# A change to a kernel

A Trainium2 kernel in raw Bass. Each change is traced through the code before it is run; then its result is given, and at the end why.

## The inputs

The reference program's inputs, by name, type and shape:

~~~text
x: float32 [32, 128, 128]
ctx_1024: float32 [32, 128, 128]
L0_xattn_Wq: float32 [128, 128]
L0_xattn_bq: float32 [128]
L0_xattn_Wk: float32 [128, 128]
L0_xattn_bk: float32 [128]
L0_xattn_Wv: float32 [128, 128]
L0_xattn_bv: float32 [128]
L0_xattn_Wo: float32 [128, 128]
L0_xattn_bo: float32 [128]
L0_ffn_Win: float32 [128, 64]
L0_ffn_bin_: float32 [64]
L0_ffn_W1: float32 [64, 16]
L0_ffn_b1: float32 [64, 16]
L0_ffn_W2: float32 [64, 16]
L0_ffn_b2: float32 [64]
L0_ffn_Wout: float32 [64, 128]
L0_ffn_bout: float32 [128]
L1_xattn_ln_gamma: float32 [128]
L1_xattn_ln_beta: float32 [128]
L1_xattn_w_q: float32 [128, 1024]
L1_xattn_w_kv: float32 [128, 2048]
L1_xattn_w_out: float32 [1024, 128]
L1_xattn_b_out: float32 [128]
L1_xattn_gate: float32 [1]
L1_ffn_Wg: float32 [128, 8]
L1_ffn_bg: float32 [8]
L1_ffn_W1: float32 [8, 128, 512]
L1_ffn_b1: float32 [8, 512]
L1_ffn_W2: float32 [8, 512, 128]
L1_ffn_b2: float32 [8, 128]
~~~

## The kernel

This version passes the check below. Parts that the changes do not touch are left out, as marked.

~~~python
from contextlib import ExitStack
import concourse.bass as bass
from concourse import mybir
F32 = mybir.dt.float32
F32R = mybir.dt.float32r
F16 = mybir.dt.float16
I32 = mybir.dt.int32
U32 = mybir.dt.uint32
ALU = mybir.AluOpType
ACT = mybir.ActivationFunctionType
AX_X = mybir.AxisListType.X
P = 128
B = 32
J = 4
G = B // J
N = J * P
TOPK = 32
BLANK = -3.0e38
M, INNER = 64, 16
HT = M * INNER // P
HEADS, DH = 16, 64
QUADS = HEADS // 4 * J
E, HID = 8, 512
HC = HID // P
LN_EPS = 1e-5
GATE_EPS = 1e-12
LEAD = 2
# ... lines 28 to 32 left out
        self.eng, self.sem, self.gone_by = eng, sem, gone_by
        self.base, self.n, self.i, self.per, self.first = 0, 0, 0, 0, 0
    def loop(self, i, first, per):
        self.base += self.n
        self.i, self.first, self.per, self.n = i, first, per, 0
# ... lines 38 to 41 left out
    def did(self, ins):
        ins.then_inc(self.sem, 1)
        self.n += 1
    def after(self):
        self.eng.wait_ge(self.sem, self.i * self.per + (self.base - self.first * self.per + self.n))
# ... lines 47 to 49 left out
def build(nc, t, out):
    with ExitStack() as ctx:
        def sb(name, shape, dt=F32):
            return ctx.enter_context(nc.sbuf_tensor(name, shape, dt))
        def sem(name):
            return ctx.enter_context(nc.semaphore(name))
        x_all = sb("x_all", [P, G, N])
# ... lines 57 to 61 left out
        x32 = sb("x32", [P, N])
        xhi = sb("xhi", [P, N], F32R)
        xlo = sb("xlo", [P, N], F32R)
# ... lines 65 to 68 left out
        hid = sb("hid", [P, 8, N])
        w0raw = sb("w0raw", [P, 4, P])
        w0T = sb("w0T", [P, 3, P])
        wvo = sb("wvo", [P, P])
        ctxA = hid[:, 0, :]
        qA = hid[:, 1, :]
        kA = hid[:, 2, :]
        vA = hid[:, 3, :]
# ... lines 77 to 84 left out
        boA = sb("boA", [P, P])
        boB = sb("boB", [P, P])
        boC = sb("boC", [P, P])
        bo_in = sb("bo_in", [P, 3, P])
        vrows = sb("vrows", [8, P])
        w1row = sb("w1row", [HT, P])
        b1row = sb("b1row", [HT, P])
        binrow = sb("binrow", [HT, P])
        w2row = sb("w2row", [HT, P])
        crow = sb("crow", [HT, P])
        moe_b1row = sb("moe_b1row", [E * HC, P])
        cols = sb("cols", [P, 64])
        VC, CC, W2C, B1C = 0, 8, 16, 24
        bcol = sb("bcol", [P, 2, P])
        win = sb("win", [P, M])
        w2o = sb("w2o", [P, HT, P])
        wout0 = sb("wout0", [M, P])
        wzhi = sb("wzhi", [P, HT * P], F32R)
        wzlo = sb("wzlo", [P, HT * P], F32R)
        gate = sb("gate", [P, 1])
        tgate = sb("tgate", [P, 1])
        mhi = sb("mhi", [P, HEADS * P], F32R)
        mlo = sb("mlo", [P, HEADS * P], F32R)
        vohi = sb("vohi", [P, HEADS * P], F32R)
        volo = sb("volo", [P, HEADS * P], F32R)
# ... lines 110 to 124 left out
        hhi, hlo = h16[:, 0, :, :], h16[:, 1, :, :]
        wg = sb("wg", [P, E])
        bg = sb("bg", [P, E])
        b2e = sb("b2e", [E, P])
# ... lines 129 to 143 left out
        zb = vp[:, :, :].rearrange("p j n -> p (j n)").rearrange("p (k n) -> p k n", n=N)
# ... lines 145 to 147 left out
        wq_raw = vflat[:, 0:1024]
        wkv_raw = vflat[:, 1024:3072]
        wo_raw = vflat[:, 3072:4096].rearrange("p (a n) -> p a n", n=P)
        qflat = qp[:, :, :].rearrange("p h n -> p (h n)")
        wT = [qflat[:, 1024 * k:1024 * (k + 1)].rearrange("p (a n) -> p a n", n=P) for k in range(3)]
        w1b = qflat[:, 3072:4096]
        wz32 = w2hi[:, :, :].rearrange("p a n -> p (a n)").bitcast(F32)[:, 0:1024]
        woutrep = w2lo[:, :, :].rearrange("p a n -> p (a n)").bitcast(F32)[:, 0:1024].rearrange("p (k n) -> p k n", n=P)
# ... lines 156 to 162 stand in the diff
        xb_ok = sem("xb_ok")
        ld_x = sem("ld_x")
        ld_ctx = sem("ld_ctx")
        ident_ok = sem("ident_ok")
        pool_own = sem("pool_own")
        pool_own2 = sem("pool_own2")
        dve_own = sem("dve_own")
        act_own = sem("act_own")
        gone_by = sem("gone_by")
        set_pe = sem("set_pe")
        set_act = sem("set_act")
        set_dve = sem("set_dve")
        xn_ok = sem("xn_ok")
        xn_turned = sem("xn_turned")
        x32_ok = sem("x32_ok")
        xsplit_ok = sem("xsplit_ok")
        ctx_turned = sem("ctx_turned")
        ctxA_ok = sem("ctxA_ok")
        x_done = [sem(f"x_done{p}") for p in range(3)]
        a_q, a_k, a_v, a_s, a_t, a_o = map(sem, ("a_q", "a_k", "a_v", "a_s", "a_t", "a_o"))
        a_qe, a_ke, a_ve, a_se, a_te = map(sem, ("a_qe", "a_ke", "a_ve", "a_se", "a_te"))
# ... lines 184 to 186 left out
        b_z, b_r, b_o = map(sem, ("b_z", "b_r", "b_o"))
# ... lines 188 to 192 left out
        d_hi = sem("d_hi")
        d_h = sem("d_h")
        d_l1, d_g, d_l2, d_comb, d_store = map(sem, ("d_l1", "d_g", "d_l2", "d_comb", "d_store"))
        SIGNALS = {
            "pe": (xn_turned, ctx_turned, a_q, a_k, a_v, a_s, a_t, a_o, b_z, b_o, c_fed, c_s, c_t, c_pv,
                   d_lg, d_gt, d_b2, d_l1, d_l2),
            "act": (x32_ok, ctxA_ok, a_qe, a_ke, a_ve, a_se, a_te, a_exp, b_r, c_qe, c_exp, c_te, d_ex, d_g, d_gte,
                    d_hi),
            "dve": (xn_ok, xsplit_ok, a_first, a_p, c_ve, c_max, c_norm, c_csplit, d_lgs, d_gate,
                    d_init, d_comb, d_h, *x_done),
            "pool": (c_c32, e_split, ctx_kept, xb_ok),
        }
# ... lines 205 to 211 stand in the diff
            return a[:, P * j:P * (j + 1)]
        def bank(b):
            return ps[:, b, :]
# ... lines 215 to 221 left out
                FEEDS += [("q", s, 0), ("q", s, 1)]
            FEEDS += [("v", s, 0)]
# ... lines 224 to 232 stand in the diff
        def _(sp):
# ... lines 234 to 242 stand in the diff
                sp.dma_start(ctx_raw[:, :].rearrange("p (j d) -> p j d", j=J),
                             c_v[:, bass.ds(i, 1), :, :].rearrange("t a j d -> t (a j) d")).then_inc(ld_ctx, 16)
            def load_expert(e):
                sp.wait_ge(e_split, LEAD + e)
                sp.sem_inc(gone_by, 1)
                sp.dma_start(w1_raw[:, :].unsqueeze(1),
                             t["L1_ffn_W1"].rearrange("e p h -> p e h")[:, bass.ds(e, 1), :]).then_inc(ld_e, 16)
                sp.dma_start(w2_raw[:, :, :],
                             t["L1_ffn_W2"].rearrange("e (c p) n -> p e c n", p=P)[:, bass.ds(e, 1), :, :]
# ... lines 252 to 301 stand in the diff
            with sp.Fori(0, G) as i:
                sp.wait_ge(d_comb, LEAD + E * i + E)
                sp.sem_inc(gone_by, 1)
# ... lines 305 to 312 stand in the diff
            pool.memset(ident[:, :], 0.0).then_inc(pool_own, 1)
            pool.iota(iota_i[:, :], pattern=[[1, E]], base=0, channel_multiplier=0).then_inc(pool_own, 1)
            pool.wait_ge(pool_own, 2)
# ... lines 316 to 321 stand in the diff
                pool.tensor_tensor(x, x, bias[:, :].unsqueeze(1).to_broadcast([P, J, P]), ALU.add).then_inc(xb_ok, 1)
            def keep_ctx(i):
                pool.wait_ge(ctxA_ok, LEAD + i + 1)
                pool.tensor_copy(grp(ctxT_all, i), ctxA).then_inc(ctx_kept, 1)
            def split_expert(e):
# ... lines 327 to 333 left out
                pool.tensor_scalar(raw2, raw2, float(W2SCALE), None, ALU.mult).then_inc(pool_own, 1)
                pool.wait_ge(pool_own, 3 * e + 4)
                pool.tensor_copy(w2, raw2).then_inc(pool_own, 1)
                pool.tensor_tensor(l, raw, w.bitcast(F32), ALU.subtract).then_inc(pool_own2, 1)
                pool.wait_ge(pool_own, 3 * e + 5)
                pool.tensor_tensor(l2, raw2, w2, ALU.subtract).then_inc(e_split, 1)
            def a_step(g):
# ... lines 341 to 347 stand in the diff
            a_step(0)
            with pool.Fori(0, G - 2) as i:
                a_step(i + 1)
                split_expert(i)
            add_bias(G - 1, 2 * G, boB)
# ... lines 353 to 358 left out
            with pool.Fori(0, G - 1) as i:
                add_bias(i, C_NORM + 1 + i, boC)
                for j in range(J):
                    pool.wait_ge(c_s, LEAD + QUADS * i + 4 * j + 4)
                    pool.tensor_copy(blk(c32, j), blk(grp(ctxT_all, i + 1), j)).then_inc(c_c32, 1)
            add_bias(G - 1, C_NORM + G, boC)
        @block.tensor
        def _(pe):
            start(pe, "pe")
            def turn(dst, src, n=P, mark=None):
                ins = pe.transpose(dst, src, ident[0:n, 0:n])
                if mark is not None:
                    ins.then_inc(mark, 1)
            def split_mm(dst, wh, wl, ah, al, mark=None):
                pe.matmul(dst, wh, ah, start=True, stop=False)
                pe.matmul(dst, wh, al, start=False, stop=False)
                ins = pe.matmul(dst, wl, ah, start=False, stop=True)
                if mark is not None:
                    ins.then_inc(mark, 1)
            def turn_x(n, *free):
                pe.wait_ge(xn_ok, LEAD + n + 1)
                pe.wait_ge(x32_ok, LEAD + n)
                for s, v in free:
                    pe.wait_ge(s, LEAD + v)
                for j in range(J):
                    turn(blk(bank(TURN), j), blk(xn, j), mark=xn_turned if j == J - 1 else None)
            def turn_ctx(i, x_count):
                pe.wait_ge(ld_ctx, 16 * i + 16)
# ... lines 387 to 440 stand in the diff
                    pe.wait_ge(x_done[B_PH], LEAD + i)
                for j in js:
                    for k in range(HT):
                        ins = pe.matmul(blk(bank(2), j), blk(zb[:, k, :], j), w2o[:, k, :],
# ... lines 445 to 483 stand in the diff
                    left, right = (wT[0], wT[1]) if s < 4 else (wT[2], wo_raw)
# ... lines 485 to 496 stand in the diff
                def feed_bank(f):
                    if f < 2:
# ... lines 499 to 507 left out
                def feed_q(f):
# ... lines 509 to 511 left out
                    for k in range(2):
                        h = 4 * (s % 4) + 2 * a + k
                        w = slice(P * h, P * (h + 1))
                        split_mm(b[:, N // 2 * k:N // 2 * (k + 1)], mhi[:, w], mlo[:, w], xhi[:, c], xlo[:, c],
                                 mark=c_fed if k else None)
# ... lines 517 to 571 left out
            def logits(n):
                pe.wait_ge(x32_ok, LEAD + D_NORM + n + 1)
# ... lines 574 to 576 left out
            def d_step(i, first=False, last=False):
                def layer1(e):
                    for c in range(HC):
                        if e == 0:
                            pe.wait_ge(d_g, LEAD + E * HC * i)
                        else:
                            pe.wait_ge(d_g, LEAD + E * HC * i + HC * (e - 1) + c + 1)
                        w = slice(HID * e + P * c, HID * e + P * (c + 1))
                        split_mm(bank(c), w1hi[:, w], w1lo[:, w], xhi[:, :], xlo[:, :], mark=d_l1)
                def layer2(e):
                    pe.wait_ge(d_h, LEAD + E * i + e + 1)
                    pe.wait_ge(d_comb, LEAD + E * i + e - 1)
                    for j in range(J):
                        for c in range(HC):
# ... lines 591 to 594 left out
                            ins = pe.matmul(dst, blk(hlo[:, k, :], j), w2hi[:, w, :], start=False, stop=(c == HC - 1))
                    ins.then_inc(d_l2, 1)
                pe.wait_ge(xsplit_ok, LEAD + 2 * G + i + 1)
                for s in range(E + 1):
                    if s < E:
# ... lines 600 to 606 stand in the diff
                        ins.then_inc(d_gt, 1)
                    if s == 4 and not last:
# ... lines 609 to 615 stand in the diff
                        ins.then_inc(d_b2, 1)
# ... lines 617 to 629 left out
        def _(act):
            start(act, "act")
            def empty_turn(n, aff, *freed):
                act.wait_ge(xn_turned, LEAD + n + 1)
                for s, v in freed:
                    act.wait_ge(s, LEAD + v)
                if aff:
                    act.activation(x32[:, :], bank(TURN), ACT.Identity, scale=cols[:, VC + 2:VC + 3],
                                   bias=cols[:, VC + 3:VC + 4]).then_inc(x32_ok, 1)
                else:
                    act.activation(x32[:, :], bank(TURN), ACT.Copy).then_inc(x32_ok, 1)
            def empty_ctx(g):
                act.wait_ge(ctx_turned, LEAD + g + 1)
                act.wait_ge(a_v, LEAD + g)
# ... lines 644 to 669 stand in the diff
                act.wait_ge(a_t, LEAD + g)
                for j in range(J):
                    ins = act.activation(blk(eA, j), blk(sA, j), ACT.Exp, bias=negA[:, j:j + 1])
                ins.then_inc(a_exp, 1)
            def a_turned(g):
                act.wait_ge(a_t, LEAD + g + 1)
                act.wait_ge(a_o, LEAD + g)
                act.activation(ptA, bank(6), ACT.Copy).then_inc(a_te, 1)
            def b_hidden(i, ks):
# ... lines 679 to 717 stand in the diff
            b_hidden(G - 1, range(HT))
            empty_turn(C_NORM, True, (b_z, HT * G), (xsplit_ok, G))
            def c_step(i, first=False, last=False, tail=False):
                for s in range(QUADS, QUADS + 3) if tail else range(QUADS):
                    for f, (kind, fs, a) in enumerate(FEEDS):
                        if fs == s and kind == "q":
                            h = 4 * (s % 4) + 2 * a
                            act.wait_ge(c_fed, LEAD + NF * i + f + 1)
                            act.activation(qp[:, h:h + 2, :].rearrange("p h n -> p (h n)"), bank(4 + f % 2),
                                           ACT.Copy).then_inc(c_qe, 1)
                    u = s - 1
                    if u < QUADS and (u >= 0 or not first):
# ... lines 730 to 732 left out
                        for a in range(4):
                            ins = act.activation(blk(pr[:, u % 4, :], a), blk(bank(u % 2), a), ACT.Exp, scale=-1.0,
                                                 bias=nmax[:, u % 4, a:a + 1], accum_out=psums[:, u % 4, a:a + 1])
                        ins.then_inc(c_exp, 1)
                    u = s - 3
                    if u < QUADS and (u >= 0 or not first):
# ... lines 739 to 741 left out
                        act.activation(pt[:, u % 2, :], bank(2 + u % 2), ACT.Copy).then_inc(c_te, 1)
# ... lines 743 to 752 left out
            def d_step(i, last):
                for e in range(E):
                    act.wait_ge(d_h, LEAD + E * i + e - 1)
                    for c in range(HC):
# ... lines 757 to 770 stand in the diff
                        gate_exp(i + 1)
# ... lines 772 to 774 left out
        def _(dve):
# ... lines 776 to 811 left out
            MOMENTS, RSTD, SCALE = 2 * J + 1, 11, J - 1
            NORM = MOMENTS + RSTD + SCALE
            def norm(src, n):
                moments(src)
                rstd()
                scale(src, n)
            def split_x(n):
                dve.wait_ge(x32_ok, LEAD + n + 1)
# ... lines 820 to 861 stand in the diff
                for r in range(TOPK // 8):
                    src = sA if r == 0 else work
                    for j in range(J):
                        own.did(dve.max(top8[:, r, j, :], blk(src, j)))
# ... lines 866 to 885 left out
            def a_update(g, xb_count):
                dve.wait_ge(a_o, LEAD + g + 1)
                dve.wait_ge(xb_ok, LEAD + xb_count)
                own.after()
                for j in range(J):
                    xj = blk(grp(x_all, g), j)
                    dve.scalar_tensor_tensor(xj, blk(bank(6), j), rA[:, j:j + 1], xj, ALU.mult,
                                             ALU.add).then_inc(x_done[A_PH], 1)
            def b_update(i, xb_count):
                dve.wait_ge(b_o, LEAD + i + 1)
                dve.wait_ge(xb_ok, LEAD + xb_count)
                x = grp(x_all, i)
                dve.tensor_tensor(x, x, bank(2), ALU.add).then_inc(x_done[B_PH], 1)
            def ab_step(i, more=True):
# ... lines 900 to 919 stand in the diff
            own.end_loop(G - 2)
            ab_step(G - 2, False)
            def split_ctx(src, j):
                own.did(dve.tensor_copy(blk(chi, j), src))
                own.after()
                dve.tensor_tensor(blk(clo, j), src, blk(chi, j).bitcast(F32), ALU.subtract).then_inc(c_csplit, 1)
# ... lines 926 to 936 left out
            def c_step(i, first=False, last=False, tail=False):
                nxt = None if tail else x_all[:, 0, :] if last else grp(x_all, i + 1)
                for s in range(QUADS, QUADS + 5) if tail else range(QUADS):
                    if s % 4 == 0 and (s >= 8 or not first):
# ... lines 941 to 945 left out
                        dve.tensor_tensor(xj, xj, bank(6)[:, 0:P], ALU.add).then_inc(x_done[C_PH], 1)
# ... lines 947 to 986 left out
            with dve.Fori(1, G - 1) as i:
                own.loop(i, 1, QUADS + 2 * NORM + 1 + 1 + J)
                c_step(i)
            own.end_loop(G - 2)
            c_step(G - 1, last=True)
# ... lines 992 to 999 stand in the diff
                dve.wait_ge(d_store, 16 * LEAD + 16 * i)
                dve.tensor_tensor(acc[:, :], grp(x_all, i), bank(6), ALU.add).then_inc(d_init, 1)
# ... lines 1002 to 1004 left out
            def gate_logits(n):
# ... lines 1006 to 1011 left out
                dve.tensor_tensor(lg[:, :, :], lg[:, :, :], bcast(lmax[:, :]), ALU.subtract).then_inc(d_lgs, 1)
# ... lines 1013 to 1048 left out
            def d_step(i, last):
                dve.wait_ge(d_gate, LEAD + i + 1)
                for s in range(1, E + 3):
# ... lines 1052 to 1058 left out
                    if s >= 3:
                        e = s - 3
                        dve.wait_ge(d_l2, LEAD + E * i + e + 1)
                        for j in range(J):
                            ins = dve.scalar_tensor_tensor(blk(acc, j), blk(bank(4 + e % 2), j), gw[:, j, e:e + 1],
# ... lines 1064 to 1079 left out
            gate_logits(0)
            gates(0)
# ... lines 1082 to 1088 stand in the diff
_INS = ['x', 'ctx_1024', 'L0_xattn_Wq', 'L0_xattn_bq', 'L0_xattn_Wk', 'L0_xattn_bk', 'L0_xattn_Wv', 'L0_xattn_bv',
        'L0_xattn_Wo', 'L0_xattn_bo', 'L0_ffn_Win', 'L0_ffn_bin_', 'L0_ffn_W1', 'L0_ffn_b1', 'L0_ffn_W2',
        'L0_ffn_b2', 'L0_ffn_Wout', 'L0_ffn_bout', 'L1_xattn_ln_gamma', 'L1_xattn_ln_beta', 'L1_xattn_w_q',
        'L1_xattn_w_kv', 'L1_xattn_w_out', 'L1_xattn_b_out', 'L1_xattn_gate', 'L1_ffn_Wg', 'L1_ffn_bg',
# ... lines 1093 to 1107 left out
~~~

## The check

Each version is built for the chip and then run in the instruction-level simulator with its race detector on. The run must end, and the outputs must be finite and agree with the reference within bounds. A version can fail by a data race, a semaphore race, a deadlock, NaN or inf, wrong values, a read of memory that it has not written, or a refusal by the build. The simulator fills memory that was never written with NaN and refuses most reads of bytes that still belong to an earlier tile. The race detector takes semaphore waits and drains, with what follows from them, as order. Queue order serves between TensorE's matmuls and transposes, except in the row-tile case below; on another engine it does not order a compute instruction's write after an earlier compute instruction's read, whatever the distance. It also counts as data races, when nothing orders them, two engines on one PSUM bank and 32-partition quadrant, reads included; two matmuls from different row tiles of one tiling mode into one bank and quadrant; and two Pool instructions in which different Q7 cores both read or both write the same 16 partitions, the cores being counted from each operand's start partition. A wait on an engine's compute instruction covers its earlier compute instructions. Most reads of SBUF or PSUM bytes last written under another tensor's name are refused, padding included.

## Change 1, to the kernel above

~~~diff
--- before.py
+++ after.py
@@ -156,7 +156,9 @@
         ps = ctx.enter_context(nc.psum_tensor("ps", [P, 8, N], F32))
         ld_w0 = sem("ld_w0")
         ld_rows = sem("ld_rows")
+        ld_small = sem("ld_small")
         ld_w = sem("ld_w")
+        ld_wo = sem("ld_wo")
         ld_e = sem("ld_e")
         e_split = sem("e_split")
         ctx_kept = sem("ctx_kept")
@@ -205,7 +207,7 @@
         def start(eng, who):
             for s in SIGNALS[who]:
                 eng.sem_inc(s, LEAD)
-        NW0, NROWS, NLW = 4, 23, 3
+        NW0, NROWS, NSMALL, NLW, NWO = 4, 14, 10, 3, P // INNER
         def grp(a, i):
             return a[:, bass.ds(i, 1), :].rearrange("p a n -> p (a n)")
         def blk(a, j):
@@ -224,9 +226,10 @@
         NF = len(FEEDS)
         def q_before(f):
             return sum(kind == "q" for kind, _, _ in FEEDS[:f])
-        SETUP_BANKS = (0, 1, 6)
+        SETUP_BANKS = (0, 1, 2)
         def four_heads(w, s):
             return w[:, :].rearrange("p (g a o n) -> p g a o n", g=2, a=4, o=2)[:, s % 4 // 2, :, s % 2, :]
+        Z_BANKS = (0, 1, 4)
         TURN = 7
         block = ctx.enter_context(nc.Block())
         @block.sync
@@ -234,9 +237,7 @@
             sp.sem_inc(d_store, 16 * LEAD)
             x_v = t["x"].rearrange("(g j) t d -> t g j d", j=J)
             c_v = t["ctx_1024"].rearrange("(g j) t d -> t g j d", j=J)
-            def load(i):
-                sp.dma_start(grp(x_all, i).rearrange("p (j d) -> p j d", j=J),
-                             x_v[:, bass.ds(i, 1), :, :].rearrange("t a j d -> t (a j) d")).then_inc(ld_x, 16)
+            def load_ctx(i):
                 if not isinstance(i, int):
                     sp.wait_ge(ctx_turned, LEAD + i)
                     sp.sem_inc(gone_by, 1)
@@ -252,50 +253,38 @@
                              .rearrange("p a c n -> p (a c) n")).then_inc(ld_e, 16)
                 sp.wait_ge(ld_e, 32 * e + 32)
                 sp.sem_inc(gone_by, 1)
-            load(0)
+            sp.dma_start(x_all[:, 0, :].rearrange("p (j d) -> p j d", j=J), x_v[:, 0, :, :]).then_inc(ld_x, 16)
             for k, name in enumerate(("L0_xattn_Wq", "L0_xattn_Wk", "L0_xattn_Wv", "L0_xattn_Wo")):
                 sp.dma_start(w0raw[:, k, :], t[name]).then_inc(ld_w0, 16)
+            load_ctx(0)
             def row(a):
                 return a.rearrange("(a n) -> a n", a=1)
-            n = 0
             for r, name in enumerate(("L0_xattn_bq", "L0_xattn_bk", "L1_xattn_ln_gamma", "L1_xattn_ln_beta",
                                       "L0_xattn_bv")):
                 sp.dma_start(vrows[r:r + 1, :], row(t[name])).then_inc(ld_rows, 16)
-                n += 1
             sp.dma_start(vrows[5:6, 0:M], row(t["L0_ffn_b2"])).then_inc(ld_rows, 16)
             sp.dma_start(vrows[5:6, M:P], row(t["L0_ffn_b2"])).then_inc(ld_rows, 16)
             for r in (6, 7):
                 sp.dma_start(vrows[r:r + 1, :], row(t["L0_xattn_bq"])).then_inc(ld_rows, 16)
-            n += 4
             flat = "(k q) h -> k (q h)"
             sp.dma_start(w1row[:, :], t["L0_ffn_W1"].rearrange(flat, k=HT)).then_inc(ld_rows, 16)
             sp.dma_start(b1row[:, :], t["L0_ffn_b1"].rearrange(flat, k=HT)).then_inc(ld_rows, 16)
             sp.dma_start(w2row[:, :], t["L0_ffn_W2"].rearrange(flat, k=HT)).then_inc(ld_rows, 16)
             sp.dma_start(binrow[:, 0:M // HT], t["L0_ffn_bin_"].rearrange("(k q) -> k q", k=HT)).then_inc(ld_rows, 16)
             sp.dma_start(moe_b1row[:, :], t["L1_ffn_b1"].rearrange("e (c p) -> (e c) p", p=P)).then_inc(ld_rows, 16)
-            for r, name in enumerate(("L0_xattn_bo", "L0_ffn_bout", "L1_xattn_b_out")):
-                sp.dma_start(bo_in[:, r, :], row(t[name]).to_broadcast([P, P])).then_inc(ld_rows, 16)
-            sp.dma_start(gate[:, :], row(t["L1_xattn_gate"]).to_broadcast([P, 1])).then_inc(ld_rows, 16)
-            sp.dma_start(bg[:, :], row(t["L1_ffn_bg"]).to_broadcast([P, E])).then_inc(ld_rows, 16)
-            sp.dma_start(wg[:, :], t["L1_ffn_Wg"]).then_inc(ld_rows, 16)
-            sp.dma_start(b2e[:, :], t["L1_ffn_b2"]).then_inc(ld_rows, 16)
-            sp.dma_start(win[:, :], t["L0_ffn_Win"]).then_inc(ld_rows, 16)
-            sp.dma_start(wout0[:, :], t["L0_ffn_Wout"]).then_inc(ld_rows, 16)
-            sp.dma_start(w1b, row(t["L0_ffn_W1"].rearrange("m h -> (m h)")).to_broadcast([P, M * INNER])).then_inc(ld_rows, 16)
-            n += 15
-            assert n + 0 == NROWS + 1, n
+            sp.dma_start(wq_raw, t["L1_xattn_w_q"]).then_inc(ld_w, 16)
+            sp.dma_start(wkv_raw, t["L1_xattn_w_kv"]).then_inc(ld_w, 16)
+            sp.dma_start(wo_raw, t["L1_xattn_w_out"].rearrange("(a p) n -> p a n", p=P)).then_inc(ld_w, 16)
+            sp.dma_start(x_all[:, 1, :].rearrange("p (j d) -> p j d", j=J), x_v[:, 1, :, :]).then_inc(ld_x, 16)
             wo4 = t["L0_ffn_Wout"].rearrange("(k q) n -> q k n", k=HT)
             for q in range(P // INNER):
                 sp.dma_start(woutrep[INNER * q:INNER * (q + 1), :, :],
-                             wo4[q:q + 1, :, :].to_broadcast([INNER, HT, P])).then_inc(ld_w, 16)
-            sp.dma_start(wq_raw, t["L1_xattn_w_q"]).then_inc(ld_w, 16)
-            sp.dma_start(wkv_raw, t["L1_xattn_w_kv"]).then_inc(ld_w, 16)
-            sp.dma_start(wo_raw, t["L1_xattn_w_out"].rearrange("(a p) n -> p a n", p=P)).then_inc(ld_w, 16)
+                             wo4[q:q + 1, :, :].to_broadcast([INNER, HT, P])).then_inc(ld_wo, 16)
+            sp.dma_start(x_all[:, 2:G, :].rearrange("p g (j d) -> p g j d", j=J), x_v[:, 2:G, :, :]).then_inc(ld_x, 16)
             with sp.Fori(1, G) as i:
-                sp.wait_ge(ld_x, 16 * i)
                 sp.wait_ge(ld_ctx, 16 * i)
                 sp.sem_inc(gone_by, 1)
-                load(i)
+                load_ctx(i)
                 load_expert(i - 1)
             load_expert(G - 1)
             out_v = out.rearrange("(g j) t d -> t g j d", j=J)
@@ -305,8 +294,6 @@
                 sp.dma_start(out_v[:, bass.ds(i, 1), :, :].rearrange("t a j d -> t (a j) d"),
                              acc[:, :].rearrange("p (j d) -> p j d", j=J)).then_inc(d_store, 16)
             sp.wait_ge(d_store, 16 * LEAD + 16 * G)
-        NROWS += 1
-        NLW += P // INNER
         @block.gpsimd
         def _(pool):
             start(pool, "pool")
@@ -316,6 +303,17 @@
             pool.affine_select(out=ident[:, :], in_=ident[:, :], compare_op=ALU.not_equal, fill=1.0, base=0,
                                pattern=[[-1, P]], channel_multiplier=1).then_inc(ident_ok, 1)
             pool.tensor_copy(iota[:, :], iota_i[:, :]).then_inc(ident_ok, 1)
+            def row(a):
+                return a.rearrange("(a n) -> a n", a=1)
+            for r, name in enumerate(("L0_xattn_bo", "L0_ffn_bout", "L1_xattn_b_out")):
+                pool.dma_start(bo_in[:, r, :], row(t[name]).to_broadcast([P, P])).then_inc(ld_small, 16)
+            pool.dma_start(gate[:, :], row(t["L1_xattn_gate"]).to_broadcast([P, 1])).then_inc(ld_small, 16)
+            pool.dma_start(win[:, :], t["L0_ffn_Win"]).then_inc(ld_small, 16)
+            pool.dma_start(w1b, row(t["L0_ffn_W1"].rearrange("m h -> (m h)")).to_broadcast([P, M * INNER])).then_inc(ld_small, 16)
+            pool.dma_start(wout0[:, :], t["L0_ffn_Wout"]).then_inc(ld_small, 16)
+            pool.dma_start(bg[:, :], row(t["L1_ffn_bg"]).to_broadcast([P, E])).then_inc(ld_small, 16)
+            pool.dma_start(wg[:, :], t["L1_ffn_Wg"]).then_inc(ld_small, 16)
+            pool.dma_start(b2e[:, :], t["L1_ffn_b2"]).then_inc(ld_small, 16)
             def add_bias(i, count, bias):
                 pool.wait_ge(xn_ok, LEAD + count)
                 x = grp(x_all, i).rearrange("p (j d) -> p j d", j=J)
@@ -341,7 +339,7 @@
                 keep_ctx(g + 1)
                 add_bias(g + 1, 2 * g + 2, boA)
                 if isinstance(g, int):
-                    pool.wait_ge(set_dve, 12)
+                    pool.wait_ge(set_dve, 13)
                 add_bias(g, 2 * g + 3, boB)
             keep_ctx(0)
             add_bias(0, 1, boA)
@@ -387,54 +385,45 @@
                 pe.wait_ge(x32_ok, LEAD + x_count)
                 for j in range(J):
                     turn(blk(bank(TURN), j), blk(ctx_raw, j), mark=ctx_turned if j == J - 1 else None)
-            pe.wait_ge(ident_ok, 2)
-            pe.wait_ge(ld_w0, 16 * NW0)
-            for k, w in enumerate((0, 1, 3)):
-                turn(blk(bank(0), k), w0raw[:, w, :], mark=set_pe if k == 2 else None)
-            pe.wait_ge(set_dve, 1)
-            pe.wait_ge(ld_rows, 16 * NROWS)
-            cb = bank(1)
-            turn(cb[:, VC:VC + 8], vrows[:, :], 8)
-            turn(cb[:, CC:CC + 8], crow[:, :], 8)
-            turn(cb[:, W2C:W2C + 8], w2row[:, :], 8)
-            turn(cb[:, B1C:B1C + 32], moe_b1row[:, :], 32, mark=set_pe)
-            pe.wait_ge(set_act, 2)
-            pe.wait_ge(set_dve, 2)
-            pe.matmul(blk(bank(2), 0), w0raw[:, 2, :], w0T[:, 2, :], start=True, stop=True)
-            pe.matmul(blk(bank(2), 1), bcol[:, 0, :], w0T[:, 2, :], start=True, stop=True)
-            pe.matmul(blk(bank(2), 2), bcol[0:M, 1, :], wout0[:, :], start=True, stop=True).then_inc(set_pe, 1)
-            def a_front(g, x_count):
-                pe.wait_ge(x32_ok, LEAD + x_count)
-                pe.wait_ge(a_ke, LEAD + g)
-                pe.matmul(bank(3), w0T[:, 0, :], x32[:, :], start=True, stop=True).then_inc(a_q, 1)
+            def a_key(g):
+                pe.wait_ge(a_qe, LEAD + g)
                 pe.wait_ge(ctxA_ok, LEAD + g + 1)
+                pe.matmul(bank(3), w0T[:, 1, :], ctxA, start=True, stop=True).then_inc(a_k, 1)
+            def a_value(g):
                 pe.wait_ge(a_ve, LEAD + g)
+                pe.wait_ge(ctxA_ok, LEAD + g + 1)
                 for j in range(J):
                     ins = pe.matmul(blk(bank(4), j), blk(ctxA, j), wvo[:, :], start=True, stop=True)
                 ins.then_inc(a_v, 1)
+            def a_query(g, x_count):
+                pe.wait_ge(x32_ok, LEAD + x_count)
+                pe.wait_ge(a_ke, LEAD + g + 1)
+                pe.matmul(bank(3), w0T[:, 0, :], x32[:, :], start=True, stop=True).then_inc(a_q, 1)
+            def a_scores(g):
                 pe.wait_ge(a_qe, LEAD + g + 1)
-                pe.matmul(bank(3), w0T[:, 1, :], ctxA, start=True, stop=True).then_inc(a_k, 1)
-                pe.wait_ge(a_ke, LEAD + g + 1)
                 pe.wait_ge(a_se, LEAD + g)
                 for j in range(J):
                     ins = pe.matmul(blk(bank(5), j), blk(qA, j), blk(kA, j), start=True, stop=True)
                 ins.then_inc(a_s, 1)
-            def a_back(g):
+            def a_turn(g):
                 pe.wait_ge(a_p, LEAD + J * g + J)
                 pe.wait_ge(x_done[A_PH], LEAD + J * g)
                 for j in range(J):
                     turn(blk(bank(6), j), blk(eA, j), mark=a_t if j == J - 1 else None)
+            def a_attend(g):
                 pe.wait_ge(a_te, LEAD + g + 1)
                 pe.wait_ge(a_ve, LEAD + g + 1)
                 for j in range(J):
                     ins = pe.matmul(blk(bank(6), j), blk(ptA, j), blk(vA, j), start=True, stop=True)
                 ins.then_inc(a_o, 1)
-            def b_hidden(i):
+            def b_hidden(i, v_count):
                 pe.wait_ge(xsplit_ok, LEAD + i + 1)
                 for k in range(HT):
-                    pe.wait_ge(b_r, LEAD + HT * i + max(k - 1, 0))
+                    pe.wait_ge(b_r, LEAD + HT * i + max(k - 2, 0))
+                    if k == 2:
+                        pe.wait_ge(a_ve, LEAD + v_count)
                     w = slice(P * k, P * (k + 1))
-                    split_mm(bank(k % 2), wzhi[:, w], wzlo[:, w], xhi[:, :], xlo[:, :], mark=b_z)
+                    split_mm(bank(Z_BANKS[k % 3]), wzhi[:, w], wzlo[:, w], xhi[:, :], xlo[:, :], mark=b_z)
             def b_out(i, js):
                 if js[0] == 0:
                     pe.wait_ge(b_r, LEAD + HT * i + HT)
@@ -445,39 +434,70 @@
                                         start=(k == 0), stop=(k == HT - 1))
                 if js[-1] == J - 1:
                     ins.then_inc(b_o, 1)
-            def ahead(g, more):
+            def ab_step(i, more=True):
+                g = i + 1
+                b_hidden(i, g + 1)
                 if more:
-                    turn_x(2 * g + 1)
-                    turn_ctx(g + 1, 2 * g + 2)
-                    a_front(g + 1, 2 * g + 2)
-                    turn_x(2 * g + 2, (ctxA_ok, g + 2))
+                    turn_ctx(g + 1, 2 * g + 1)
+                b_out(i, (0,))
+                if more:
+                    a_key(g + 1)
+                a_turn(g)
+                b_out(i, (1,))
+                a_attend(g)
+                if more:
+                    a_value(g + 1)
+                b_out(i, (2,))
+                if more:
+                    turn_x(2 * g + 1, (ctxA_ok, g + 2))
+                b_out(i, (3,))
+                if more:
+                    a_query(g + 1, 2 * g + 2)
+                    a_scores(g + 1)
+                    turn_x(2 * g + 2)
                 else:
                     turn_x(2 * g + 1)
-            def ab_step(i, more=True):
-                b_hidden(i)
-                b_out(i, (0, 1))
-                a_back(i + 1)
-                b_out(i, (2, 3))
-                ahead(i + 1, more)
-            pe.wait_ge(set_act, 3)
+            pe.wait_ge(ident_ok, 2)
+            pe.wait_ge(ld_w0, 16 * NW0)
+            for k, w in enumerate((0, 1, 3)):
+                turn(blk(bank(0), k), w0raw[:, w, :], mark=set_pe if k == 2 else None)
             turn_x(0)
             turn_ctx(0, 1)
-            a_front(0, 1)
+            pe.wait_ge(set_act, 1)
+            pe.matmul(blk(bank(2), 0), w0raw[:, 2, :], w0T[:, 2, :], start=True, stop=True).then_inc(set_pe, 1)
+            pe.wait_ge(ld_rows, 16 * NROWS)
+            cb = bank(1)
+            turn(cb[:, VC:VC + 8], vrows[:, :], 8)
+            turn(cb[:, W2C:W2C + 8], w2row[:, :], 8)
+            turn(cb[:, B1C:B1C + 32], moe_b1row[:, :], 32)
+            pe.wait_ge(set_dve, 1)
+            turn(cb[:, CC:CC + 8], crow[:, :], 8, mark=set_pe)
+            a_key(0)
+            pe.wait_ge(set_act, 2)
+            a_value(0)
+            a_query(0, 1)
+            pe.wait_ge(set_dve, 2)
+            pe.wait_ge(ld_small, 16 * NSMALL)
+            pe.matmul(blk(bank(2), 1), bcol[:, 0, :], w0T[:, 2, :], start=True, stop=True)
+            pe.matmul(blk(bank(2), 2), bcol[0:M, 1, :], wout0[:, :], start=True, stop=True).then_inc(set_pe, 1)
+            a_scores(0)
             pe.wait_ge(ld_w, 16 * NLW)
             for k in range(3):
                 for half in range(2):
                     s = 2 * k + half
                     b = SETUP_BANKS[s % 3]
+                    if s == 2:
+                        pe.wait_ge(set_dve, 3)
                     if s >= 3:
                         pe.wait_ge(set_act, s + 1)
                     for a in range(4):
                         src = (wq_raw if k == 0 else wkv_raw[:, 1024 * (k - 1):1024 * k])
                         turn(blk(bank(b), a), blk(src, 4 * half + a), mark=set_pe if a == 3 else None)
-            for s in range(8):
+            def per_head(s):
                 b = SETUP_BANKS[s % 3]
                 pe.wait_ge(set_act, min(9, 7 + s))
                 if s >= 3:
-                    pe.wait_ge(set_dve, 5 + s - 3)
+                    pe.wait_ge(set_dve, 6 + s - 3)
                 for a in range(4):
                     h = 8 * (s % 4 // 2) + 2 * a + s % 2
                     r = DH * (h % 2)
@@ -485,12 +505,25 @@
                     ins = pe.matmul(blk(bank(b), a), left[r:r + DH, h // 2, :], right[r:r + DH, h // 2, :],
                                     start=True, stop=True)
                 ins.then_inc(set_pe, 1)
-            a_back(0)
-            ahead(0, True)
+            turn_ctx(1, 1)
+            a_key(1)
+            a_turn(0)
+            a_attend(0)
+            a_value(1)
+            for s in range(3):
+                per_head(s)
+            turn_x(1, (ctxA_ok, 2))
+            a_query(1, 2)
+            a_scores(1)
+            for s in range(3, 5):
+                per_head(s)
+            turn_x(2)
+            for s in range(5, 8):
+                per_head(s)
             with pe.Fori(0, G - 2) as i:
                 ab_step(i)
             ab_step(G - 2, False)
-            b_hidden(G - 1)
+            b_hidden(G - 1, G)
             b_out(G - 1, (0, 1, 2, 3))
             turn_x(C_NORM)
             def c_step(i, first=False, last=False, tail=False):
@@ -600,7 +633,7 @@
                         layer1(s)
                     if s == 0 and not first:
                         layer2(-1)
-                    if s == 1:
+                    if s == 2:
                         pe.wait_ge(d_gate, LEAD + i + 1)
                         for j in range(J):
                             ins = pe.transpose(bank(6)[0:E, P * j:P * (j + 1)], gw[:, j, :], ident[:, :])
@@ -609,7 +642,7 @@
                         turn_x(D_NORM + 1 + i)
                     if s >= 2:
                         layer2(s - 2)
-                    if s == 2:
+                    if s == 3:
                         pe.wait_ge(d_gte, LEAD + i + 1)
                         for j in range(J):
                             ins = pe.matmul(blk(bank(6), j), gT[:, P * j:P * (j + 1)], b2e[:, :], start=True, stop=True)
@@ -644,26 +677,22 @@
                 act.wait_ge(a_k, LEAD + g)
                 act.wait_ge(ctx_kept, LEAD + g)
                 act.activation(ctxA, bank(TURN), ACT.Copy).then_inc(ctxA_ok, 1)
-            act.wait_ge(set_pe, 1)
-            act.activation(w0T[:, :, :].rearrange("p a n -> p (a n)"), bank(0)[:, 0:3 * P], ACT.Copy).then_inc(set_act, 1)
-            act.wait_ge(set_pe, 2)
-            act.activation(cols[:, 0:B1C + 32], bank(1)[:, 0:B1C + 32], ACT.Copy).then_inc(set_act, 1)
-            act.wait_ge(ld_rows, 16 * NROWS)
-            act.activation(tgate[:, :], gate[:, :], ACT.Tanh).then_inc(act_own, 1)
-            act.wait_ge(set_pe, 3)
-            act.activation(wvo[:, :], blk(bank(2), 0), ACT.Copy).then_inc(set_act, 1)
-            def a_front(g):
+            def a_key(g):
+                act.wait_ge(a_k, LEAD + g + 1)
+                act.wait_ge(a_s, LEAD + g)
+                act.activation(kA, bank(3), ACT.Identity, bias=cols[:, VC + 1:VC + 2]).then_inc(a_ke, 1)
+            def a_value(g):
+                act.wait_ge(a_v, LEAD + g + 1)
+                act.wait_ge(a_o, LEAD + g)
+                act.activation(vA, bank(4), ACT.Copy).then_inc(a_ve, 1)
+            def a_query(g):
                 act.wait_ge(a_q, LEAD + g + 1)
                 act.wait_ge(a_s, LEAD + g)
                 act.activation(qA, bank(3), ACT.Identity, bias=cols[:, VC:VC + 1]).then_inc(a_qe, 1)
-                act.wait_ge(a_k, LEAD + g + 1)
-                act.activation(kA, bank(3), ACT.Identity, bias=cols[:, VC + 1:VC + 2]).then_inc(a_ke, 1)
+            def a_scores(g):
                 act.wait_ge(a_s, LEAD + g + 1)
                 act.wait_ge(a_exp, LEAD + g)
                 act.activation(sA, bank(5), ACT.Copy, scale=P ** -0.5).then_inc(a_se, 1)
-                act.wait_ge(a_v, LEAD + g + 1)
-                act.wait_ge(a_o, LEAD + g)
-                act.activation(vA, bank(4), ACT.Copy).then_inc(a_ve, 1)
             def a_exps(g):
                 act.wait_ge(a_first, LEAD + g + 1)
                 act.wait_ge(a_se, LEAD + g + 1)
@@ -679,39 +708,66 @@
                 act.wait_ge(b_o, LEAD + i)
                 for k in ks:
                     act.wait_ge(b_z, LEAD + HT * i + k + 1)
-                    act.activation(zb[:, k, :], bank(k % 2), ACT.Relu, bias=cols[:, CC + k:CC + k + 1]).then_inc(b_r, 1)
-            def ahead(g, more, *freed):
+                    act.activation(zb[:, k, :], bank(Z_BANKS[k % 3]), ACT.Relu, bias=cols[:, CC + k:CC + k + 1]).then_inc(b_r, 1)
+            def ab_step(i, more=True):
+                g = i + 1
+                b_hidden(i, range(0, 4))
+                a_exps(g)
+                b_hidden(i, range(4, HT))
                 if more:
+                    empty_ctx(g + 1)
+                    a_key(g + 1)
+                a_turned(g)
+                if more:
+                    a_value(g + 1)
                     empty_turn(2 * g + 1, False, (xsplit_ok, g))
-                    empty_ctx(g + 1)
-                    a_front(g + 1)
-                    empty_turn(2 * g + 2, False, (a_q, g + 2), *freed)
+                    a_query(g + 1)
+                    a_scores(g + 1)
+                    empty_turn(2 * g + 2, False, (a_q, g + 2), (b_z, HT * i + HT))
                 else:
-                    empty_turn(2 * g + 1, False, (xsplit_ok, g), *freed)
-            def ab_step(i, more=True):
-                b_hidden(i, range(0, 4))
-                a_exps(i + 1)
-                b_hidden(i, range(4, HT))
-                a_turned(i + 1)
-                ahead(i + 1, more, (b_z, HT * i + HT))
+                    empty_turn(2 * g + 1, False, (xsplit_ok, g), (b_z, HT * i + HT))
+            act.wait_ge(set_pe, 1)
+            act.activation(w0T[:, :, :].rearrange("p a n -> p (a n)"), bank(0)[:, 0:3 * P], ACT.Copy).then_inc(set_act, 1)
             empty_turn(0, False)
             empty_ctx(0)
-            a_front(0)
+            act.wait_ge(set_pe, 2)
+            act.activation(wvo[:, :], blk(bank(2), 0), ACT.Copy).then_inc(set_act, 1)
+            act.wait_ge(set_pe, 3)
+            act.activation(cols[:, 0:B1C + 32], bank(1)[:, 0:B1C + 32], ACT.Copy).then_inc(set_act, 1)
+            act.wait_ge(set_act, 3)
+            a_key(0)
+            a_value(0)
+            a_query(0)
+            a_scores(0)
+            act.wait_ge(ld_small, 16 * NSMALL)
+            act.activation(tgate[:, :], gate[:, :], ACT.Tanh).then_inc(act_own, 1)
             for s in range(6):
-                act.wait_ge(set_pe, 4 + s)
+                act.wait_ge(set_pe, 5 + s)
                 act.activation(wT[s // 2][:, 4 * (s % 2):4 * (s % 2) + 4, :].rearrange("p a n -> p (a n)"),
                                bank(SETUP_BANKS[s % 3]), ACT.Copy).then_inc(set_act, 1)
-            act.wait_ge(act_own, 1)
-            for s in range(8):
-                act.wait_ge(set_pe, 10 + s)
+            def per_head(s):
+                act.wait_ge(set_pe, 11 + s)
                 src = bank(SETUP_BANKS[s % 3]).rearrange("p (a n) -> p a n", n=P)
                 if s < 4:
                     act.activation(four_heads(mhi, s), src, ACT.Copy, scale=-1.0 / 8).then_inc(act_own, 1)
                 else:
                     act.activation(four_heads(vohi, s), src, ACT.Copy, scale=tgate[:, 0:1]).then_inc(act_own, 1)
+            act.wait_ge(act_own, 1)
             a_exps(0)
+            empty_ctx(1)
+            a_key(1)
             a_turned(0)
-            ahead(0, True)
+            a_value(1)
+            for s in range(3):
+                per_head(s)
+            empty_turn(1, False)
+            a_query(1)
+            a_scores(1)
+            for s in range(3, 5):
+                per_head(s)
+            empty_turn(2, False, (a_q, 2))
+            for s in range(5, 8):
+                per_head(s)
             with act.Fori(0, G - 2) as i:
                 ab_step(i)
             ab_step(G - 2, False)
@@ -757,14 +813,15 @@
                         act.wait_ge(d_l1, LEAD + E * HC * i + HC * e + c + 1)
                         act.activation(hid[:, HC * (e % 2) + c, :], bank(c), ACT.Gelu,
                                        bias=cols[:, B1C + HC * e + c:B1C + HC * e + c + 1]).then_inc(d_g, 1)
-                    k = slice(HC * (e % 2), HC * (e % 2 + 1))
-                    act.wait_ge(d_g, LEAD + E * HC * i + HC * (e + 1))
-                    act.wait_ge(d_l2, LEAD + E * i + e - 1)
-                    act.activation(hhi[:, k, :], hid[:, k, :], ACT.Copy).then_inc(d_hi, 1)
-                    if e == 1:
+                    if e == 2:
                         act.wait_ge(d_gt, LEAD + i + 1)
                         act.wait_ge(d_b2, LEAD + i)
                         act.activation(gT[:, :], bank(6)[0:E, :], ACT.Copy, scale=float(W2SCALE)).then_inc(d_gte, 1)
+                    if e < E - 1:
+                        k = slice(HC * (e % 2), HC * (e % 2 + 1))
+                        act.wait_ge(d_g, LEAD + E * HC * i + HC * (e + 1))
+                        act.wait_ge(d_l2, LEAD + E * i + e - 1)
+                        act.activation(hhi[:, k, :], hid[:, k, :], ACT.Copy).then_inc(d_hi, 1)
                     if e == 4 and not last:
                         empty_turn(D_NORM + 1 + i, False, (d_lg, i + 1))
                     if e == 6 and not last:
@@ -820,42 +877,6 @@
                 own.did(dve.tensor_copy(xhi[:, :], x32[:, :]))
                 own.after()
                 dve.tensor_tensor(xlo[:, :], x32[:, :], xhi[:, :].bitcast(F32), ALU.subtract).then_inc(xsplit_ok, 1)
-            dve.wait_ge(ld_rows, 16 * NROWS)
-            own.did(dve.tensor_tensor(crow[:, :].rearrange("k (q h) -> k q h", h=INNER),
-                                      w1row[:, :].rearrange("k (q h) -> k q h", h=INNER),
-                                      binrow[:, 0:M // HT].unsqueeze(2).to_broadcast([HT, M // HT, INNER]), ALU.mult))
-            own.after()
-            dve.tensor_tensor(crow[:, :], crow[:, :], b1row[:, :], ALU.add).then_inc(set_dve, 1)
-            dve.wait_ge(set_act, 2)
-            own.did(dve.tensor_copy(bcol[:, 0, :], cols[:, VC + 4:VC + 5].to_broadcast([P, P])))
-            dve.tensor_copy(bcol[0:M, 1, :], cols[0:M, VC + 5:VC + 6].to_broadcast([M, P])).then_inc(set_dve, 1)
-            dve.wait_ge(set_act, 3)
-            own.did(dve.tensor_tensor(boA[:, :], blk(bank(2), 1), bo_in[:, 0, :], ALU.add))
-            own.did(dve.tensor_tensor(boB[:, :], blk(bank(2), 2), bo_in[:, 1, :], ALU.add))
-            dve.wait_ge(act_own, 1)
-            own.did(dve.tensor_scalar(boC[:, :], bo_in[:, 2, :], tgate[:, 0:1], None, ALU.mult))
-            dve.wait_ge(ld_x, 16)
-            norm(x_all[:, 0, :], 0)
-            own.did(dve.tensor_tensor(wz32.rearrange("p (m h) -> p m h", h=INNER),
-                                      w1b.rearrange("p (m h) -> p m h", h=INNER),
-                                      win[:, :].unsqueeze(2).to_broadcast([P, M, INNER]), ALU.mult))
-            own.after()
-            own.did(dve.tensor_copy(wzhi[:, :], wz32))
-            own.after()
-            dve.tensor_tensor(wzlo[:, :], wz32, wzhi[:, :].bitcast(F32), ALU.subtract).then_inc(set_dve, 1)
-            dve.wait_ge(ld_w, 16 * NLW)
-            for k in range(HT):
-                ins = dve.tensor_scalar(w2o[:, k, :], woutrep[:, k, :], cols[:, W2C + k:W2C + k + 1], None, ALU.mult)
-            ins.then_inc(set_dve, 1)
-            for s in range(8):
-                dve.wait_ge(act_own, 2 + s)
-                src = bank(SETUP_BANKS[s % 3]).rearrange("p (a n) -> p a n", n=P)
-                if s < 4:
-                    dve.scalar_tensor_tensor(four_heads(mlo, s), src, -1.0 / 8, four_heads(mhi, s).bitcast(F32),
-                                             ALU.mult, ALU.subtract).then_inc(set_dve, 1)
-                else:
-                    dve.scalar_tensor_tensor(four_heads(volo, s), src, tgate[:, 0:1], four_heads(vohi, s).bitcast(F32),
-                                             ALU.mult, ALU.subtract).then_inc(set_dve, 1)
             def choose(g):
                 dve.wait_ge(a_se, LEAD + g + 1)
                 dve.sem_inc(gone_by, 1)
@@ -900,20 +921,64 @@
                 g = i + 1
                 choose(g)
                 if more:
-                    dve.wait_ge(ld_x, 16 * (i + 2) + 16)
                     norm(grp(x_all, i + 2), 2 * g + 1)
                 a_update(g, 2 * i + 2)
-                b_update(i, 2 * i + 3)
                 dve.wait_ge(x_done[A_PH], LEAD + J * g + J)
                 norm(grp(x_all, g), 2 * g + 2 if more else 2 * g + 1)
+                b_update(i, 2 * i + 3)
                 split_x(2 * g + 2 if more else 2 * g + 1)
+            dve.wait_ge(ld_x, 16)
+            norm(x_all[:, 0, :], 0)
+            dve.wait_ge(ld_rows, 16 * NROWS)
+            own.did(dve.tensor_tensor(crow[:, :].rearrange("k (q h) -> k q h", h=INNER),
+                                      w1row[:, :].rearrange("k (q h) -> k q h", h=INNER),
+                                      binrow[:, 0:M // HT].unsqueeze(2).to_broadcast([HT, M // HT, INNER]), ALU.mult))
+            own.after()
+            dve.tensor_tensor(crow[:, :], crow[:, :], b1row[:, :], ALU.add).then_inc(set_dve, 1)
+            dve.wait_ge(set_act, 3)
+            own.did(dve.tensor_copy(bcol[:, 0, :], cols[:, VC + 4:VC + 5].to_broadcast([P, P])))
+            dve.tensor_copy(bcol[0:M, 1, :], cols[0:M, VC + 5:VC + 6].to_broadcast([M, P])).then_inc(set_dve, 1)
+            dve.wait_ge(ld_small, 16 * NSMALL)
+            dve.wait_ge(set_pe, 4)
+            own.did(dve.tensor_tensor(boA[:, :], blk(bank(2), 1), bo_in[:, 0, :], ALU.add))
+            own.after()
+            dve.tensor_tensor(boB[:, :], blk(bank(2), 2), bo_in[:, 1, :], ALU.add).then_inc(set_dve, 1)
             choose(0)
+            own.did(dve.tensor_tensor(wz32.rearrange("p (m h) -> p m h", h=INNER),
+                                      w1b.rearrange("p (m h) -> p m h", h=INNER),
+                                      win[:, :].unsqueeze(2).to_broadcast([P, M, INNER]), ALU.mult))
+            own.after()
+            own.did(dve.tensor_copy(wzhi[:, :], wz32))
+            own.after()
+            dve.tensor_tensor(wzlo[:, :], wz32, wzhi[:, :].bitcast(F32), ALU.subtract).then_inc(set_dve, 1)
+            a_update(0, 1)
+            def per_head(s):
+                dve.wait_ge(act_own, 2 + s)
+                src = bank(SETUP_BANKS[s % 3]).rearrange("p (a n) -> p a n", n=P)
+                if s < 4:
+                    dve.scalar_tensor_tensor(four_heads(mlo, s), src, -1.0 / 8, four_heads(mhi, s).bitcast(F32),
+                                             ALU.mult, ALU.subtract).then_inc(set_dve, 1)
+                else:
+                    dve.scalar_tensor_tensor(four_heads(volo, s), src, tgate[:, 0:1], four_heads(vohi, s).bitcast(F32),
+                                             ALU.mult, ALU.subtract).then_inc(set_dve, 1)
+            dve.wait_ge(ld_wo, 16 * NWO)
+            for k in range(HT):
+                ins = dve.tensor_scalar(w2o[:, k, :], woutrep[:, k, :], cols[:, W2C + k:W2C + k + 1], None, ALU.mult)
+            ins.then_inc(set_dve, 1)
             dve.wait_ge(ld_x, 32)
             norm(x_all[:, 1, :], 1)
-            a_update(0, 1)
+            for s in range(3):
+                per_head(s)
             dve.wait_ge(x_done[A_PH], LEAD + J)
             norm(x_all[:, 0, :], 2)
+            dve.wait_ge(act_own, 1)
+            own.did(dve.tensor_scalar(boC[:, :], bo_in[:, 2, :], tgate[:, 0:1], None, ALU.mult))
+            for s in range(3, 5):
+                per_head(s)
             split_x(2)
+            for s in range(5, 8):
+                per_head(s)
+            dve.wait_ge(ld_x, 48)
             with dve.Fori(0, G - 2) as i:
                 own.loop(i, 0, CHOOSE + 2 * NORM + 1)
                 ab_step(i)
@@ -992,8 +1057,13 @@
             c_step(G - 1, tail=True)
             def split_h(i, e):
                 k = slice(HC * (e % 2), HC * (e % 2 + 1))
-                dve.wait_ge(d_hi, LEAD + E * i + e + 1)
                 dve.wait_ge(d_l2, LEAD + E * i + e - 1)
+                if e < E - 1:
+                    dve.wait_ge(d_hi, LEAD + (E - 1) * i + e + 1)
+                else:
+                    dve.wait_ge(d_g, LEAD + E * HC * i + E * HC)
+                    own.did(dve.tensor_copy(hhi[:, k, :], hid[:, k, :]))
+                    own.after()
                 dve.tensor_tensor(hlo[:, k, :], hid[:, k, :], hhi[:, k, :], ALU.subtract).then_inc(d_h, 1)
             def acc_init(i):
                 dve.wait_ge(d_b2, LEAD + i + 1)
@@ -1082,7 +1152,7 @@
             use_gates()
             GATES = 2 + 3 + 2 * J + 1 + 2 + 1 + 1 + 1 + 1 + 1 + 1
             with dve.Fori(0, G - 1) as i:
-                own.loop(i, 0, GATES + NORM + 1)
+                own.loop(i, 0, GATES + NORM + 2)
                 d_step(i, False)
             own.end_loop(G - 1)
             d_step(G - 1, True)
~~~

### Trace

1. Hunks in order.
- Semaphores `ld_small` and `ld_wo` are new. The counts become NROWS 14, NSMALL 10, NLW 3, NWO 8.
- `SETUP_BANKS` becomes (0, 1, 2), and `Z_BANKS` (0, 1, 4) is new.
- SP: `load` becomes `load_ctx`. x arrives in three DMAs on `ld_x`; the loop's `sp.wait_ge(ld_x, 16 * i)` is gone.
- Pool: ten small DMAs are issued from its queue on `ld_small`, and the `set_dve` wait goes from 12 to 13.
- PE: `a_front`, `a_back` and `ahead` are split into smaller steps, and setup is interleaved with phase A.
- PE phase D: the gate transpose and the b2 product each move one step later.
- ACT: same interleaving, `Z_BANKS`, later `gT`, and `d_hi` only for e < 7.
- DVE: setup is reordered, with `norm(x_all[:, 0, :], 0)` first and `boA` later. `split_h` for e = 7 makes `hhi` itself. `own.loop` takes NORM + 2.

2. Do the DMA totals agree? `ld_rows`: 5 + 2 + 2 + 5 = 14. `ld_small`: 3 + gate, win, w1b, wout0, bg, wg, b2e = 10. `ld_w`: 3. `ld_wo`: 128/16 = 8. Each is waited on only at its full total, so mixed completions inside these groups do no harm.

3. `set_pe`: w0T is 1, wvo 2, cols 3, the two bias products 4, the six weight turns 5 to 10, the heads 11 to 18. ACT waits on `5 + s` and `11 + s`; these agree.
`set_act`: w0T 1, wvo 2, cols 3, wT 4 to 9. The turn s = 3 waits for 4, bank 0's evacuation. Head 0 waits for 7, which covers wT[0] and wT[1]. Head 2 waits for 9.
`set_dve`: crow 1, bcol 2, boB 3, wzlo 4, w2o 5, heads 6 to 13. Head 3 waits for 6, head 0's last read of bank 0. Pool's 13 is the last head.

4. Bank 2 in setup: the wvo product is read by ACT before `cols`. The later products wait for `set_dve` 2, which DVE raises after `set_act` 3. Turn s = 2 waits for `set_dve` 3, after boA and boB have read bank 2. The bank is ordered.

5. Bank 4 is shared by `a_value` and z for k = 2, 5. At k = 2 PE has `pe.wait_ge(a_ve, LEAD + v_count)` with v_count = g + 1, so ACT has emptied V of group g. The next `a_value` comes after `b_out`'s `b_r` wait for all eight z blocks. That closes the bank.

6. `zb` lies over `vp`, which holds the raw weights. ACT reaches `b_hidden` only after head 7's wait for `set_pe` 18, and `wo_raw`'s last PE read is head 7.

7. Phase D: `d_hi` now rises seven times per group, and DVE waits on `(E - 1) * i + e + 1`. For i = 1, e = 0 that is LEAD + 8, the eighth rise. For e = 7, DVE waits for `d_g` at E * HC * (i + 1), copies, counts one through `own.did`, and calls `own.after()`. The loop count rises by that one. This agrees.

8. `ld_x`: do three DMAs share one semaphore while in flight together? SP issues `x_all[:, 0, :]`, later `x_all[:, 1, :]`, later `x_all[:, 2:G, :]`, each with `.then_inc(ld_x, 16)`. Between the first and second SP only issues other DMAs. No `wait_ge` stands in the printed stretch, nor between the second and third. The one wait that kept an x load behind the earlier one, `sp.wait_ge(ld_x, 16 * i)`, was removed.

9. Who waits at intermediate values? DVE: `dve.wait_ge(ld_x, 16)` before norm 0, `dve.wait_ge(ld_x, 32)` before norm 1, and 48 before the loop. The Trainium skill, in "DMA: Bandwidth & Descriptors", says that a DMA's 16 increments come from up to 16 engines that finish independently, and that two DMAs in flight on one semaphore can satisfy the first's threshold before its data has landed.
So 16 can be made of part of DMA 0 and part of DMA 1. Issue order on SP does not close this; the same page says completion is not FIFO per issuing engine. 48, the total, is unambiguous. This is a semaphore race, met at the first instructions of the DVE stream.

10. `boA`: who writes it before its first read? Pool runs `keep_ctx(0)` and then `add_bias(0, 1, boA)`. Its waits are `ctxA_ok` at LEAD + 1 and `xn_ok` at LEAD + 1. Norm 0 formerly followed the write of `boA`; now it is DVE's first work. `boA` is written only after `dve.wait_ge(set_pe, 4)`, and PE reaches that fourth rise after `a_query(0, 1)`, hence after `ctxA_ok` 1. The `set_dve` 13 wait lies later, inside `a_step(0)`.
So Pool reads `boA` with no order against its write, and most likely before any write. This is a second fault: a data race, with unwritten bytes (NaN) read.

11. Deadlock? `a_update(0, 1)` needs `xb_ok` 1, which Pool raises without a later dependency. Head s = 3 on PE needs `set_dve` 6, whose DVE work follows norm 1 and `a_update(0, 1)`; those need `a_attend(0)`, earlier on PE. Pool's wait for 13 holds boB for group 0 and what Pool issues behind it, first needed after head 7. No cycle appears.

12. Weighing: two faults stand. Pool's read of `boA` comes after its ten DMA issues and the ctx copy. With the one at 16, the `ld_x` waits sit first on DVE; it is ambiguous on every schedule, while the second x DMA is put in flight by SP without waiting. The forecast is a semaphore race on `ld_x`, with the `boA` race or unwritten read as the next candidate.

Verdict before the run: it fails with a semaphore race (chance of passing: 4 in 100).

### Result

The version read memory that it had not written, or went out of bounds.

~~~text
RuntimeError: Attempt to read data for sbuf tensor boA (id: 26) accessed memory that's uninitialized
~~~

## Trying a fix

Step 10 found it: the uninitialized tensor `boA` is read by `add_bias(0, 1, boA)`. Pool needs `set_dve` 3. Step 8's `ld_x` needs separate semaphores. Step 3 missed a sibling: `split_x(2)` precedes heads 5 to 7, so z may overwrite banks 0 to 1 early; PE needs 13.

~~~diff
--- before.py
+++ after.py
@@ -165,4 +165,6 @@
         xb_ok = sem("xb_ok")
         ld_x = sem("ld_x")
+        ld_x1 = sem("ld_x1")
+        ld_x2 = sem("ld_x2")
         ld_ctx = sem("ld_ctx")
         ident_ok = sem("ident_ok")
@@ -276,10 +278,10 @@
             sp.dma_start(wkv_raw, t["L1_xattn_w_kv"]).then_inc(ld_w, 16)
             sp.dma_start(wo_raw, t["L1_xattn_w_out"].rearrange("(a p) n -> p a n", p=P)).then_inc(ld_w, 16)
-            sp.dma_start(x_all[:, 1, :].rearrange("p (j d) -> p j d", j=J), x_v[:, 1, :, :]).then_inc(ld_x, 16)
+            sp.dma_start(x_all[:, 1, :].rearrange("p (j d) -> p j d", j=J), x_v[:, 1, :, :]).then_inc(ld_x1, 16)
             wo4 = t["L0_ffn_Wout"].rearrange("(k q) n -> q k n", k=HT)
             for q in range(P // INNER):
                 sp.dma_start(woutrep[INNER * q:INNER * (q + 1), :, :],
                              wo4[q:q + 1, :, :].to_broadcast([INNER, HT, P])).then_inc(ld_wo, 16)
-            sp.dma_start(x_all[:, 2:G, :].rearrange("p g (j d) -> p g j d", j=J), x_v[:, 2:G, :, :]).then_inc(ld_x, 16)
+            sp.dma_start(x_all[:, 2:G, :].rearrange("p g (j d) -> p g j d", j=J), x_v[:, 2:G, :, :]).then_inc(ld_x2, 16)
             with sp.Fori(1, G) as i:
                 sp.wait_ge(ld_ctx, 16 * i)
@@ -343,4 +345,5 @@
                 add_bias(g, 2 * g + 3, boB)
             keep_ctx(0)
+            pool.wait_ge(set_dve, 3)
             add_bias(0, 1, boA)
             a_step(0)
@@ -521,4 +524,5 @@
             for s in range(5, 8):
                 per_head(s)
+            pe.wait_ge(set_dve, 13)
             with pe.Fori(0, G - 2) as i:
                 ab_step(i)
@@ -966,5 +970,5 @@
                 ins = dve.tensor_scalar(w2o[:, k, :], woutrep[:, k, :], cols[:, W2C + k:W2C + k + 1], None, ALU.mult)
             ins.then_inc(set_dve, 1)
-            dve.wait_ge(ld_x, 32)
+            dve.wait_ge(ld_x1, 16)
             norm(x_all[:, 1, :], 1)
             for s in range(3):
@@ -979,5 +983,5 @@
             for s in range(5, 8):
                 per_head(s)
-            dve.wait_ge(ld_x, 48)
+            dve.wait_ge(ld_x2, 16)
             with dve.Fori(0, G - 2) as i:
                 own.loop(i, 0, CHOOSE + 2 * NORM + 1)
~~~

`set_dve` 3 follows both bias writes, and nothing before it on DVE, PE or ACT needs `xb_ok`, so Pool's wait closes no cycle. Each x DMA now owns the count that DVE awaits. PE's wait for 13 comes after head 7 is issued, so it can be met. The risks are another hidden order fault in the unprinted parts, for instance where `acc_init` stands in phase D, or an unprinted wait on `ld_x`. Chance of passing: 77 in 100.

The patched version passed the check.

The run confirms that the `boA` read is now ordered; it was a simulator run, not one on a chip. The patch cures the fault. `set_dve` 3 stands on `boB`, one write after `boA`, so Pool's wait covers both writes. The `ld_x` split and PE's wait for 13 were not tested alone. The forecast's unprinted wait on `ld_x` was a guess at left-out lines, and the run bore out no such risk.

## Why change 1 failed

The rule is the check's own: memory must be written before most reads of it, and a semaphore wait orders only what precedes the increment it counts. Before the change DVE wrote `boA` ahead of `norm(x_all[:, 0, :], 0)`, so Pool's `xn_ok` wait covered the write. With the norm first, it no longer does. A chip could be harmed too: by the code, nothing orders the read after the write, so stale bytes could be added to `x_all`.

The trace in hindsight. Step 12 went wrong. Step 10 had the reported fault, but step 12 put it behind `ld_x` because its waits "sit first on DVE" and the one at 16 is "ambiguous on every schedule". That a wait is ambiguous on every schedule does not say which message comes first. The `boA` write, by contrast, depends on `ctxA_ok` through `a_key(0)` plus further work, so the early read was close to certain.

The `ld_x` hazard of steps 8 and 9 stands by the DMA page; no run shows the checker's verdict on it. The patched version lacks it, with one semaphore per load.

No step visited the last heads' banks. Heads 6 and 7 use banks 0 and 1, while `b_hidden(0, 2)` writes those banks after waiting on `xsplit_ok`, which `split_x(2)` raises before heads 5 to 7. Step 3 checked bank reuse only inside the setup, and step 5 only bank 4. The patched version closes this with `pe.wait_ge(set_dve, 13)` before the loop.

To carry over. When a producer is moved behind an instruction whose semaphore a consumer already waits on, check that the wait still covers the write. In forecasting the first message, do not rank an ambiguous wait above a read that comes before its write on the likely schedule merely because the wait is ambiguous on every schedule. Both need mending.
